# Tail of the attention/routing phase: earlier expert-count matmul, residual adds moved behind the table build, Silu table preload

A Trainium2 kernel in raw Bass, reviewed for correctness before it was run.

## The reference

~~~python
import numpy as np
import jax
import jax.numpy as jnp
def _softmax(x, axis=-1):
    return jax.nn.softmax(x, axis=axis)
def _gelu(x):
    return jax.nn.gelu(x, approximate=True)
def _silu(x):
    return jax.nn.silu(x)
def _sigmoid(x):
    return jax.nn.sigmoid(x)
def _layernorm(x, axis=-1, eps=1e-05):
    m = jnp.mean(x, axis=axis, keepdims=True)
    v = jnp.var(x, axis=axis, keepdims=True)
    return (x - m) / jnp.sqrt(v + eps)
def _scatter_add(tgt, idx, src, axis=0):
    return tgt.at[idx].add(src)
def _segment_sum(src, seg, n):
    return jax.ops.segment_sum(src, seg, n)
kernel_name = 'mk_adaln_d1_jaxref_r4_93bb07'
def setup_inputs(seed: int=0):
    np.random.seed(seed)
    _w = jnp.asarray
    def _L0_attn_setup():
        import jax, jax.numpy as jnp
        import numpy as np
        B, T = (4, 1024)
        D_MODEL, N_HEADS = (256, 16)
        N_SINKS, WINDOW = (4, 128)
        D_HEAD = D_MODEL // N_HEADS
        key = jax.random.key(seed)
        k1, k2, k3, k4, k5 = jax.random.split(key, 5)
        s = D_MODEL ** (-0.5)
        x = jax.random.normal(k1, (B, T, D_MODEL), dtype=jnp.float32)
        Wq = jax.random.normal(k2, (D_MODEL, D_MODEL), dtype=jnp.float32) * s
        Wk = jax.random.normal(k3, (D_MODEL, D_MODEL), dtype=jnp.float32) * s
        Wv = jax.random.normal(k4, (D_MODEL, D_MODEL), dtype=jnp.float32) * s
        Wo = jax.random.normal(k5, (D_MODEL, D_MODEL), dtype=jnp.float32) * s
        return {'x': x, 'Wq': Wq, 'Wk': Wk, 'Wv': Wv, 'Wo': Wo}
    _L0_attn_in = _L0_attn_setup()
    def _L0_ffn_setup():
        import jax, jax.numpy as jnp
        import numpy as np
        H = 256
        M = 128
        E = 16
        TOP_K = 2
        SCALE = 2.5
        NORM_TOPK = True
        B, S = (1, 256)
        def _moe(x, gate_w, w_gate, w_up, w_down, ws_gate, ws_up, ws_down):
            T = x.shape[0]
            shared = jax.nn.silu(x @ ws_gate) * (x @ ws_up) @ ws_down
            scores = jax.nn.sigmoid(x.astype(jnp.float32) @ gate_w.T.astype(jnp.float32))
            topk_w, topk_idx = jax.lax.top_k(scores, TOP_K)
            if NORM_TOPK and TOP_K > 1:
                topk_w = topk_w / (topk_w.sum(-1, keepdims=True) + 1e-20)
            topk_w = topk_w * SCALE
            route = jnp.zeros((T, E), topk_w.dtype).at[jnp.arange(T)[:, None], topk_idx].set(topk_w)
            g = jnp.einsum('th,ehm->etm', x, w_gate)
            u = jnp.einsum('th,ehm->etm', x, w_up)
            eo = jnp.einsum('etm,emh->eth', jax.nn.silu(g) * u, w_down)
            routed = jnp.einsum('te,eth->th', route.astype(x.dtype), eo)
            return routed + shared
        key = jax.random.key(seed)
        ks = jax.random.split(key, 8)
        std = 0.02
        return {'hidden_states': jax.random.normal(ks[0], (B, S, H), jnp.float32), 'gate_w': jax.random.normal(ks[1], (E, H), jnp.float32) * std, 'w_gate': jax.random.normal(ks[2], (E, H, M), jnp.float32) * std, 'w_up': jax.random.normal(ks[3], (E, H, M), jnp.float32) * std, 'w_down': jax.random.normal(ks[4], (E, M, H), jnp.float32) * std, 'ws_gate': jax.random.normal(ks[5], (H, M), jnp.float32) * std, 'ws_up': jax.random.normal(ks[6], (H, M), jnp.float32) * std, 'ws_down': jax.random.normal(ks[7], (M, H), jnp.float32) * std}
    _L0_ffn_in = _L0_ffn_setup()
    _L0_c = _w((lambda *s: np.random.randn(*s).astype(np.float32) * 0.05)(4, 256))
    _L0_wmod = _w((lambda *s: np.random.randn(*s).astype(np.float32) * 0.05)(256, 6 * 256) * 256 ** (-0.5))
    _d = {'L0_attn_x': _L0_attn_in['x'], 'L0_attn_Wq': _L0_attn_in['Wq'], 'L0_attn_Wk': _L0_attn_in['Wk'], 'L0_attn_Wv': _L0_attn_in['Wv'], 'L0_attn_Wo': _L0_attn_in['Wo'], 'L0_ffn_gate_w': _L0_ffn_in['gate_w'], 'L0_ffn_w_gate': _L0_ffn_in['w_gate'], 'L0_ffn_w_up': _L0_ffn_in['w_up'], 'L0_ffn_w_down': _L0_ffn_in['w_down'], 'L0_ffn_ws_gate': _L0_ffn_in['ws_gate'], 'L0_ffn_ws_up': _L0_ffn_in['ws_up'], 'L0_ffn_ws_down': _L0_ffn_in['ws_down'], 'L0_c': _L0_c, 'L0_wmod': _L0_wmod}
    _x0 = _d['L0_attn_x']
    _d['L0_attn_x'] = jax.random.normal(jax.random.fold_in(jax.random.key(seed), 1), (4, 1024, 256), dtype=_x0.dtype)
    del _x0
    return _d
def reference(L0_attn_x, L0_attn_Wq, L0_attn_Wk, L0_attn_Wv, L0_attn_Wo, L0_ffn_gate_w, L0_ffn_w_gate, L0_ffn_w_up, L0_ffn_w_down, L0_ffn_ws_gate, L0_ffn_ws_up, L0_ffn_ws_down, L0_c, L0_wmod):
    def _L0_attn_ref(x, Wq, Wk, Wv, Wo):
        import jax, jax.numpy as jnp
        import numpy as np
        B, T = (4, 1024)
        D_MODEL, N_HEADS = (256, 16)
        N_SINKS, WINDOW = (4, 128)
        D_HEAD = D_MODEL // N_HEADS
        b, t, d = x.shape
        def split_heads(h):
            return h.reshape(b, t, N_HEADS, D_HEAD).transpose(0, 2, 1, 3)
        q = split_heads(x @ Wq)
        k = split_heads(x @ Wk)
        v = split_heads(x @ Wv)
        sink_k, sink_v = (k[:, :, :N_SINKS], v[:, :, :N_SINKS])
        win_k = k[:, :, N_SINKS:][:, :, -WINDOW:]
        win_v = v[:, :, N_SINKS:][:, :, -WINDOW:]
        ctx_k = jnp.concatenate([sink_k, win_k], axis=2)
        ctx_v = jnp.concatenate([sink_v, win_v], axis=2)
        t_ctx = ctx_k.shape[2]
        scale = D_HEAD ** (-0.5)
        logits = jnp.einsum('bhqd,bhkd->bhqk', q, ctx_k) * scale
        rows = jnp.arange(t)[:, None]
        cols = jnp.arange(t_ctx)[None, :]
        mask = cols <= rows + (t_ctx - t)
        logits = jnp.where(mask, logits, -jnp.inf)
        w = jax.nn.softmax(logits, axis=-1)
        w = jnp.where(jnp.isnan(w), jnp.zeros_like(w), w)
        out = jnp.einsum('bhqk,bhkd->bhqd', w, ctx_v)
        out = out.transpose(0, 2, 1, 3).reshape(b, t, d)
        return out @ Wo
    def _L0_ffn_ref(hidden_states, gate_w, w_gate, w_up, w_down, ws_gate, ws_up, ws_down):
        import jax, jax.numpy as jnp
        import numpy as np
        H = 256
        M = 128
        E = 16
        TOP_K = 2
        SCALE = 2.5
        NORM_TOPK = True
        B, S = (1, 256)
        def _moe(x, gate_w, w_gate, w_up, w_down, ws_gate, ws_up, ws_down):
            T = x.shape[0]
            shared = jax.nn.silu(x @ ws_gate) * (x @ ws_up) @ ws_down
            scores = jax.nn.sigmoid(x.astype(jnp.float32) @ gate_w.T.astype(jnp.float32))
            topk_w, topk_idx = jax.lax.top_k(scores, TOP_K)
            if NORM_TOPK and TOP_K > 1:
                topk_w = topk_w / (topk_w.sum(-1, keepdims=True) + 1e-20)
            topk_w = topk_w * SCALE
            route = jnp.zeros((T, E), topk_w.dtype).at[jnp.arange(T)[:, None], topk_idx].set(topk_w)
            g = jnp.einsum('th,ehm->etm', x, w_gate)
            u = jnp.einsum('th,ehm->etm', x, w_up)
            eo = jnp.einsum('etm,emh->eth', jax.nn.silu(g) * u, w_down)
            routed = jnp.einsum('te,eth->th', route.astype(x.dtype), eo)
            return routed + shared
        b, s, h = hidden_states.shape
        x = hidden_states.reshape(-1, h)
        out = _moe(x, gate_w, w_gate, w_up, w_down, ws_gate, ws_up, ws_down)
        return out.reshape(b, s, h)
    x = L0_attn_x
    mod = (_silu(L0_c) @ L0_wmod).reshape(L0_c.shape[0], 6, 1, -1)
    sa, ca, ga, sb, cb, gb = (mod[:, 0], mod[:, 1], mod[:, 2], mod[:, 3], mod[:, 4], mod[:, 5])
    ga = (2 * (ga >= 0) - 1) * jnp.maximum(jnp.abs(ga), 0.25)
    gb = (2 * (gb >= 0) - 1) * jnp.maximum(jnp.abs(gb), 0.25)
    h = _layernorm(x, axis=-1) * (1 + ca) + sa
    x = x + ga * _L0_attn_ref(h, L0_attn_Wq, L0_attn_Wk, L0_attn_Wv, L0_attn_Wo)
    h = _layernorm(x, axis=-1) * (1 + cb) + sb
    x = x + gb * _L0_ffn_ref(h, L0_ffn_gate_w, L0_ffn_w_gate, L0_ffn_w_up, L0_ffn_w_down, L0_ffn_ws_gate, L0_ffn_ws_up, L0_ffn_ws_down)
    return x
_drawn_inputs = setup_inputs
def setup_inputs(seed=0):
    import zlib
    import numpy as np
    out = dict(_drawn_inputs(seed))
    spreads = {}
    factors = {'L0_attn_Wq': 3.3,
     'L0_attn_Wk': 3.25,
     'L0_ffn_gate_w': 8.0,
     'L0_ffn_w_gate': 8.0,
     'L0_ffn_w_up': 8.0,
     'L0_ffn_w_down': 8.0,
     'L0_ffn_ws_gate': 8.0,
     'L0_ffn_ws_up': 8.0,
     'L0_ffn_ws_down': 8.0}
    for name, (base, spread) in spreads.items():
        noise = np.random.default_rng([zlib.crc32(name.encode()), seed]).standard_normal(out[name].shape)
        drawn = base * np.exp(spread * noise) if base else spread * noise
        out[name] = jnp.asarray(drawn.astype(out[name].dtype))
    for name, factor in factors.items():
        out[name] = (out[name] * factor).astype(out[name].dtype)
    return out
~~~

## The kernel before

This version passed the check below.

Parts that the change does not touch are left out, as marked.

~~~python
from contextlib import ExitStack
import concourse.bass as bass
from concourse import mybir
ALU = mybir.AluOpType
ACT = mybir.ActivationFunctionType
AX = mybir.AxisListType
F32 = mybir.dt.float32
BF16 = mybir.dt.bfloat16
I32 = mybir.dt.int32
U32 = mybir.dt.uint32
ds = bass.ds
SP, PE = mybir.EngineType.SP, mybir.EngineType.PE
P = 128
MASKED = -1e30
EPS = 1e-5
SATURATED = 16.6355
UNROLL = 4
SPARE = 2 * UNROLL
def bass_adaln_attention_moe(nc, x, wq, wk, wv, wo, gate_w, w_gate, w_up, w_down, ws_gate, ws_up,
                             ws_down, cond, w_mod, out):
    B, T, D = x.shape
    NE, _, M = w_gate.shape
    H, SINKS, WINDOW = 16, 4, 128
    DH = D // H
    SCALE = DH ** -0.5
    TOPK, ROUTE_SCALE = 2, 2.5
    C = D // P
    CH = H // C
    HG = H // 4
    TPB = T // P
    TILES = B * TPB
    GROUP = 4
    GPB = TPB // GROUP
    CAP = B * T // P + 1
    MAX_TILES = (B * T * TOPK - NE) // P + NE
    MAX_TILES += -MAX_TILES % UNROLL
    MIN_TILES = B * T * TOPK // P
    TABLE = MAX_TILES + UNROLL
    ROWS = (NE * CAP + SPARE) * P
    NB = B * SINKS
    DA = DH + 1
    DX = D + 2
    PAD = 2.0 ** 20
    NR = NE + 2 * M
    assert WINDOW == P and D == 2 * P and M == P and H * SINKS == 64
    with ExitStack() as ctx:
        def sb(name, shape, dt=F32):
            return ctx.enter_context(nc.sbuf_tensor(name, shape, dt))
        def sem(name):
            return ctx.enter_context(nc.semaphore(name))
        slots = nc.dram_tensor("slots", (ROWS, DX), F32, kind="Internal").ap()
        ys = nc.dram_tensor("ys", (TOPK * B * T + TABLE * P, D), F32, kind="Internal").ap()
        mod_rows_out = nc.dram_tensor("mod_rows_out", (B, 4 * D), F32, kind="Internal").ap()
        bank = [ctx.enter_context(nc.psum_tensor(f"bank{i}", [P, 512], F32)) for i in range(8)]
        ident = sb("ident", [P, P])
        ident_b = sb("ident_b", [P, P], BF16)
        before_b = sb("before_b", [P, P], BF16)
        ones_b = sb("ones_b", [P, P], BF16)
        causal_b = sb("causal_b", [P, P], BF16)
        small_mask_b = sb("small_mask_b", [NB, B * H * SINKS], BF16)
# ... lines 61 to 94 left out
        GA, SB_, CB, GB = range(4)
        NORMED = slice(0, 2), slice(2, TPB - 1), slice(TPB - 1, TPB)
# ... lines 97 to 101 left out
        PT_BANK = 6, 6, 4, 6, 5
# ... lines 103 to 152 left out
        hot = sb("hot", [P, TOPK, GROUP, NE])
        mask_b = sb("mask_b", [P, GROUP, NE], BF16)
        mask_sum = sb("mask_sum", [P, NE])
        counted_b = sb("counted_b", [P, 2, NE], BF16)
        place = sb("place", [P, GROUP, NE])
        at_place = sb("at_place", [P, TOPK, GROUP, NE])
        slot_f = sb("slot_f", [P, TOPK, GROUP])
        slot_i = sb("slot_i", [P, TOPK, TPB], I32)
        val_all = sb("val_all", [P, TOPK, TILES])
        e_neg = sb("e_neg", [P, TOPK * TILES])
        score = sb("score", [P, TOPK, TILES])
        total = sb("total", [P, TILES])
        w_tok = sb("w_tok", [P, TOPK * TILES])
        steps_no = sb("steps_no", [P, TABLE])
        row_no = sb("row_no", [P, CAP - 1])
        n_e = sb("n_e", [P, NE])
        over = sb("over", [P, NE, CAP - 1])
        nt_e = sb("nt_e", [P, NE])
        ones_row = sb("ones_row", [P, NE])
        end_e = sb("end_e", [P, NE])
        tile_e = sb("tile_e", [P, TABLE])
        jump = sb("jump", [1, NE])
        past = wmod_flat[:, 0:TABLE * NE].rearrange("p (t e) -> p t e", e=NE)
        past_jump = wmod_flat[0:1, TABLE * NE:2 * TABLE * NE].rearrange("p (t e) -> p t e", e=NE)
        past_rows = sb("past_rows", [1, TABLE])
        n_over = sb("n_over", [1, MAX_TILES // UNROLL])
        n_fours = sb("n_fours", [1, 1])
        tab = sb("tab", [1, 2 * TABLE], I32)
        misc = sb("misc", [1, NE + 1], I32)
        xt = p_flat[:, 0:UNROLL * DX].rearrange("p (k d) -> p k d", d=DX)
        pt_flat = pt_win[:].rearrange("p h n -> p (h n)")
        y_sb = pt_flat[:, 0:UNROLL * D].rearrange("p (k d) -> p k d", d=D)
        row_f = sb("row_f", [P, UNROLL])
        row_all = sb("row_all", [P, TABLE], I32)
        row_i = sb("row_i", [P, UNROLL], I32)
        QUAD = 4
        RING = NE * C * 2 * M // (QUAD * TOPK * D)
        got = w_gu[:].rearrange("p (t n d) -> p t n d", n=TOPK, d=D)
        names = """
        ld_cond ld_wmod ld_small ld_wqk ld_wv ld_ws ld_exp x_small pad_dmas
        const setup_t cond_ready mod_ps mod_rows mod_ready col_ps
        col_ready mod_out mod_in sm_gate_ps sm_gate_sb
        sm_veps sm_rs sm_xnr sm_chain sm_hr sm_proj sm_vps sm_kqr sm_vr sm_log sm_sub sm_exp sm_ptp sm_ptr
        sm_ops sm_or sm_otp sm_otr sm_out sm_done
        at_ch at_xn at_xnt at_h at_q at_k at_v at_qs at_ks at_vs at_log at_sub
        at_exp at_pt at_pts at_o at_on at_ot at_ots at_out at_x
        ln_ch ln_veps ln_rstd h_cent h_ready wsd_ready
        tr_ps tr_sb gu_ps tanh_ready act_ch act_ready aps_ready act_t_sb y_ps y_added lg_ready top_ch rt_ch masks rank_ps
        rank_read slots_ready
        cnt_ps tb tables row_copied waited_apart e_ready part_ready both_ready gated_ready out_ready saved
        """.split()
        S = {n: sem(n) for n in names}
        ld_x = [sem(f"ld_x{b}") for b in range(B)]
        (xt_in, ex_tr_ps, ex_ht, ex_gu_ps, ex_silu, ex_act_sb, ex_at_ps, ex_at_sb, ex_y_ps, ex_y_sb, row_ready,
         y_out, got_in) = [
# ... lines 208 to 323 left out
        def _(pool):
# ... lines 325 to 357 left out
            c.done(pool.affine_select(out=before_b[:], in_=before_b[:], pattern=[[-1, P]], compare_op=ALU.is_ge,
                                      fill=1.0, base=0, channel_multiplier=1))
            c.done(pool.memset(ones_b[:], 1.0))
            c.done(pool.memset(v_aug[:], 1.0))
            c.done(pool.memset(counted_b[:], 0.0))
            c.done(pool.memset(pads[:], 0.0))
            c.done(pool.memset(pads[:, D:D + 1], PAD))
            c.done(pool.iota(token2[:], pattern=[[2 * P, TILES]], base=0, channel_multiplier=2,
                             allow_small_or_imprecise_dtypes=True))
            c.done(pool.iota(pad_row[:], pattern=[[P, TABLE]], base=TOPK * B * T, channel_multiplier=1,
                             allow_small_or_imprecise_dtypes=True))
            c.done(pool.memset(ones_row[:], 1.0))
            c.done(pool.iota(expert_no[:], pattern=[[1, NE]], base=0, channel_multiplier=0,
                             allow_small_or_imprecise_dtypes=True))
            c.done(pool.iota(expert_row[:], pattern=[[CAP * P, NE]], base=0, channel_multiplier=0,
                             allow_small_or_imprecise_dtypes=True))
            c.done(pool.iota(steps_no[:], pattern=[[1, TABLE]], base=0, channel_multiplier=0,
                             allow_small_or_imprecise_dtypes=True))
            c.done(pool.iota(row_no[:], pattern=[[P, CAP - 1]], base=0, channel_multiplier=0,
                             allow_small_or_imprecise_dtypes=True))
            assert c.n == N_CONST
            def rsqrt(b, n, r):
# ... lines 380 to 394 left out
            for b in range(B):
                rsqrt(b, 1, NORMED[1])
                if b > 0:
                    pool.wait_ge(S["slots_ready"], b * GPB)
                    scatter(GROUP)
                    scatter(GROUP + 1)
                    pool.wait_ge(S["y_ps"], b * TPB)
                pool.tensor_tensor(wsd_gated[:], wsd_sb[:], mbc(b, GB), ALU.mult).then_inc(S["wsd_ready"], 1)
                if b > 0:
                    scatter(GROUP + 2)
                    scatter(GROUP + 3)
                pool.wait_ge(S["slots_ready"], b * GPB + 1)
                scatter(0)
                if b + 1 < B:
# ... lines 409 to 412 left out
                scatter(3)
            pool.wait_ge(S["slots_ready"], B * GPB)
            for j in range(GROUP, TPB):
                scatter(j)
# ... lines 417 to 438 left out
        def _(act):
# ... lines 440 to 444 left out
            act.wait_ge(S["ld_cond"], 16)
            act.activation(cond_act[:], cond_in[:], ACT.Silu).then_inc(S["cond_ready"], 1)
            act.wait_ge(S["setup_t"], 1)
            copy(cond_t[:].rearrange("p c b -> p (c b)"), bank[0][:, 0:C * B]).then_inc(S["cond_ready"], 1)
# ... lines 449 to 505 left out
                    elif j == 5:
                        act.wait_ge(S["at_ot"], b + 1)
                        copy(o_t[:].rearrange("p c n -> p (c n)"), bank[6][:, 0:D]).then_inc(S["at_ots"], 1)
                    if b or j >= 2:
                        act_copy(b, j)
                    h_copy(b, j)
                    if j == 0:
                        second_keys(b, range(3, CH))
                        act.wait_ge(S["at_v"], b + 1)
                        copy(v_aug[:, :, 0:DH], bank[6][:, 0:D].rearrange("p (h s) -> p h s", s=DH))\
                            .then_inc(S["at_vs"], 1)
                    elif j == 1:
                        at_exp(b, 0)
                    elif j == 2:
                        at_exp(b, 1)
                        at_exp(b, 2)
                    elif j == 3:
                        at_exp(b, 3)
                        at_exp(b, 4)
                        at_probs(b, 2)
            tanh(B, 0)
            act_copy(B, 0)
            act_copy(B, 1)
            act.wait_ge(S["tables"], 1)
            pad_experts(act, mybir.EngineType.Activation, NE // 2)
            act.activation(e_neg[:], val_all[:].rearrange("p k t -> p (k t)"), ACT.Exp, scale=-1.0)\
                .then_inc(S["e_ready"], 1)
            act.wait_ge(S["tables"], 2)
            last4, fours = tile_count(act)
            def ex_h(k, n):
                act.wait_ge(ex_tr_ps[k], n)
                copy(ht[:, k, :, :].rearrange("p c n -> p (c n)"), bank[k % 2][:, 0:D]).then_inc(ex_ht[k], 1)
            def ex_s(k, n):
                act.wait_ge(ex_gu_ps[k], n)
                act.activation(sg[:, k, :], bank[2 + k % 2][:, 0:M], ACT.Silu).then_inc(ex_silu[k], 1)
            ex_h(0, 1)
            for k in range(UNROLL):
                ex_h((k + 1) % UNROLL, 1 if k < UNROLL - 1 else 2)
                ex_s(k, 1)
            with act.Fori(1, fours) as u:
                n = act.snap(u + 1)
                for k in range(UNROLL - 1):
                    ex_h(k + 1, n)
                    ex_s(k, n)
                ex_h(0, n + 1)
                ex_s(UNROLL - 1, n)
            for t in range(TILES):
                q, k = t // QUAD, t % (RING * QUAD)
                act.wait_ge(got_in[q % RING], 16 * (q // RING + 1))
                act.activation(got[:, k, 0, :], got[:, k, 0, :], ACT.Copy, scale=w_tok[:, t:t + 1])\
                    .then_inc(S["part_ready"], 1)
        @block.tensor
        def _(pe):
            mm = nc.tensor.matmul
            def transpose(o, i):
                n = i.shape[0]
# ... lines 562 to 574 left out
            for s in range(2 * C):
                for k in range(C):
                    last = mm(bank[2][:, s * B:(s + 1) * B], wmod_sb[:, k, s * P:(s + 1) * P], cond_t[:, k, :],
                              start=(k == 0), stop=(k == C - 1))
            last.then_inc(S["col_ps"], 1)
# ... lines 580 to 583 left out
            for n in (1, 2):
                for k in range(C):
                    last = mm(bank[4 + n][0:B, :], cond_t[:, k, :], wmod_sb[:, k, n * 2 * D:(n + 1) * 2 * D],
                              start=(k == 0), stop=(k == C - 1))
            last.then_inc(S["mod_ps"], 1)
# ... lines 589 to 593 left out
            for n, w in enumerate((wk_sb, wq_sb)):
                for c in range(C):
                    o = (n * C + c) * NB
                    for k in range(C):
                        last = mm(bank[1][:, o:o + NB], w[:, k, c * P:(c + 1) * P],
                                  sm_h[:, k, n, :, :].rearrange("p b i -> p (b i)"), start=(k == 0),
                                  stop=(k == C - 1))
# ... lines 601 to 603 left out
            for b in range(B):
                for k in range(C):
                    last = mm(bank[2 + b // 2][0:H * SINKS, (b % 2) * D:(b % 2 + 1) * D],
                              sm_hrep[:, (k * B + b) * H * SINKS:(k * B + b + 1) * H * SINKS], wv_sb[:, k, :],
                              start=(k == 0), stop=(k == C - 1))
            last.then_inc(S["sm_vps"], 1)
            pe.wait_ge(S["mod_ready"], 1)
            pe.wait_ge(S["const"], N_CONST)
            mm(bank[6][0:NB, 0:D], pick_rows[:], mod[:, 2 * D:3 * D], start=True, stop=True)\
                .then_inc(S["sm_gate_ps"], 1)
            pe.wait_ge(S["sm_kqr"], 1 + C)
            logits = bank[4][0:NB, 0:B * H * SINKS].rearrange("q (b h k) -> q b h k", b=B, h=H)
            mm(bank[4][0:NB, 0:B * H * SINKS], ident_b[0:NB, 0:NB], small_mask_b[:], start=True, stop=False,
               skip_group_check=True)
            for c in range(C):
                last = mm(logits.rearrange("q b (c i) k -> q c i b k", c=C)[:, c], sm_q_t[:, c, :],
                          sink_kt[:, c, :, :].rearrange("p i (b k) -> p i b k", b=B), start=False,
                          stop=(c == C - 1), skip_group_check=True)
            last.then_inc(S["sm_log"], 1)
            pe.wait_ge(S["sm_exp"], 1)
# ... lines 624 to 630 left out
            for b in range(B):
                last = mm(bank[6][0:NB, 0:H * DA], sm_pt[:, b, :], sink_v[:, b * H * DA:(b + 1) * H * DA],
                          start=(b == 0), stop=(b == B - 1))
            last.then_inc(S["sm_ops"], 1)
# ... lines 635 to 641 left out
            for k in range(C):
                last = mm(bank[7][0:NB, 0:D], sm_ot[:, k, :], wo_sb[:, k, :], start=(k == 0), stop=(k == C - 1))
            last.then_inc(S["sm_out"], 1)
            pe.wait_ge(S["ld_ws"], 48)
            def at_qkv(b):
                pe.wait_ge(S["at_h"], b * C + C)
                for w, c, o, s in ((wk_sb, 0, bank[5][:, 0:P], "at_k"), (wq_sb, 0, bank[4][:, 0:P], None),
                                   (wq_sb, 1, bank[4][:, P:2 * P], None), (wk_sb, 1, bank[4][:, 2 * P:3 * P], "at_q")):
                    for k in range(C):
                        last = mm(o, w[:, k, c * P:(c + 1) * P], at_ht[:, k, :], start=(k == 0), stop=(k == C - 1))
                    if s:
                        last.then_inc(S[s], 1)
                for k in range(C):
                    last = mm(bank[6][:, 0:D], at_ht[:, k, :], wv_sb[:, k, :], start=(k == 0), stop=(k == C - 1))
                last.then_inc(S["at_v"], 1)
            def at_sinks(b):
                pe.wait_ge(S["at_qs"], b * 2 + 1)
                for c in range(C):
                    last = mm(bank[7][:, c * CH * SINKS:(c + 1) * CH * SINKS], qt[:, c, :],
                              sink_kt[:, c, :, ds(b * SINKS, SINKS)], start=True, stop=True)
                last.then_inc(S["at_log"], 1)
            def at_logits(b, g):
# ... lines 664 to 666 left out
                if g == 0:
                    pe.wait_ge(S["at_ks"], b + 1)
                    pe.wait_ge(S["at_qs"], b * 2 + 2)
                mm(o, ident_b[:], causal_b[:].unsqueeze(1).to_broadcast([P, 4, P]), start=True, stop=False,
                   skip_group_check=True)
                c, i = divmod(4 * g, CH)
                mm(o, qt[:, c, :], kt_bd[:, c, i:i + 4, :].rearrange("p i n -> p (i n)"), start=False, stop=True,
                   skip_group_check=True).then_inc(S["at_log"], 1)
            def at_probs_t(b, g):
                (wait_apart if g == HG else type(pe).wait_ge)(pe, S["at_exp"], b * (HG + 1) + g + 1)
# ... lines 677 to 685 left out
            def at_values(b):
                wait_apart(pe, S["at_pts"], b * (HG + 1) + HG + 1)
                mm(bank[7][:, 0:H * DA], pt_sink[:], sink_v[:, ds(b * (H * DA), H * DA)], start=True, stop=False,
                   skip_group_check=True)
                for h in range(H):
                    last = mm(bank[7][:, h * DA:(h + 1) * DA], pt_win[:, h, :], v_aug[:, h, :], start=False,
                              stop=(h == H - 1), skip_group_check=True)
                last.then_inc(S["at_o"], 1)
            def at_out_t(b):
# ... lines 695 to 699 left out
            def at_project(b):
                pe.wait_ge(S["at_ots"], b + 1)
                for k in range(C):
                    last = mm(bank[5][:, 0:D], o_t[:, k, :], wo_sb[:, k, :], start=(k == 0), stop=(k == C - 1))
                last.then_inc(S["at_out"], 1)
            def tr(b, j):
# ... lines 706 to 709 left out
            def gate_up(b, j, first=False):
# ... lines 711 to 714 left out
                for k in range(C):
                    last = mm(bank[1][:, 0:NR], ht[:, (j - 1) % UNROLL, k, :], w_route[:, k, :],
                              start=(k == 0), stop=(k == C - 1))
                last.then_inc(S["gu_ps"], 1)
# ... lines 719 to 723 left out
            def down(b, j, first=False):
# ... lines 725 to 729 left out
                if j == 2 or j == GROUP + 2:
                    pe.wait_ge(S["rank_read"], b * GPB + j // GROUP)
                mm(bank[3][:, 0:D], act_t[:, (j - 3) % UNROLL, :], wsd_gated[:], start=True, stop=True)\
                    .then_inc(S["y_ps"], 1)
            def rank(b, j):
                g = 1 if j == 1 else 0
                pe.wait_ge(S["masks"], b * GPB + 1 - g)
                pe.wait_ge(S["y_added"], b * TPB + j - 3)
                o = bank[3][:, D:D + GROUP * NE]
                mm(o, ones_b[:], counted_b[:, g, :].unsqueeze(1).to_broadcast([P, GROUP, NE]), start=True,
                   stop=False, skip_group_check=True)
                last = mm(o, before_b[:], mask_b[:].rearrange("p t e -> p (t e)"), start=False, stop=False,
                          skip_group_check=True)
                for i in range(GROUP - 1):
                    last = mm(bank[3][:, D + (i + 1) * NE:D + GROUP * NE], ones_b[:],
                              mask_b[:, i:i + 1, :].to_broadcast([P, GROUP - 1 - i, NE]), start=False,
                              stop=(i == GROUP - 2), skip_group_check=True)
                last.then_inc(S["rank_ps"], 1)
            for b in range(B):
# ... lines 749 to 763 left out
                        at_logits(b, 3)
                        at_probs_t(b, 1)
                    elif j == 4:
                        at_probs_t(b, 3)
                        at_probs_t(b, 4)
                    elif j == 5:
                        at_out_t(b)
                    if before or j >= 2:
                        act_tr(b, j, b == 0)
                    if (before and j == 1) or j == GROUP + 1:
                        rank(b, j)
                    if j == 5:
                        at_project(b)
                    elif j == TPB - 1 and b + 1 < B:
                        at_tr(b + 1)
                    tr(b, j)
                    if before or j >= 3:
                        down(b, j, b == 0)
                    if j == 3:
                        at_probs_t(b, 2)
                    elif j == 4:
                        at_values(b)
            gate_up(B, 0)
            act_tr(B, 0)
            down(B, 0)
            act_tr(B, 1)
            rank(B, 1)
            down(B, 1)
            down(B, 2)
            pe.wait_ge(S["rank_read"], B * GPB)
            pe.wait_ge(S["rt_ch"], RT_CH * GPB * B)
            mm(bank[0][:, 0:NE], ones_b[:], counted_b[:, 0, :], start=True, stop=True).then_inc(S["cnt_ps"], 1)
            pe.wait_ge(S["tables"], 2)
            pe.wait_ge(S["ld_exp"], 16 * (2 * C + 1))
            last4, fours = tile_count(pe)
            def ex_tr(k, n):
                pe.wait_ge(xt_in[k], n * 16)
                for c in range(C):
                    last = transpose(bank[k % 2][:, c * P:(c + 1) * P], xt[:, k, c * P:(c + 1) * P])
                last.then_inc(ex_tr_ps[k], 1)
            def ex_gu(k, e, n):
                pe.wait_ge(ex_ht[k], n)
                for c in range(C):
                    last = mm(bank[2 + k % 2][:, 0:2 * M], ht[:, k, c, :], w_gu[:, ds(e + c * NE * 2 * M, 2 * M)],
                              start=(c == 0), stop=(c == C - 1))
                last.then_inc(ex_gu_ps[k], 1)
            def ex_at(k, n):
                pe.wait_ge(ex_act_sb[k], n)
                transpose(bank[4 + k % 2][:, 0:P], act_sb[:, k, :]).then_inc(ex_at_ps[k], 1)
            def ex_dn(k, e, n):
                pe.wait_ge(ex_at_sb[k], n)
                mm(bank[6 + k % 2][:, 0:D], act_t[:, k, :], w_dn[:, ds(e, D)], start=True, stop=True)\
                    .then_inc(ex_y_ps[k], 1)
            e = table(PE, 0, UNROLL, (NE - 1) * 2 * M)
            ex_tr(0, 1)
            for k in range(UNROLL):
                ex_tr((k + 1) % UNROLL, 1 if k < UNROLL - 1 else 2)
                ex_gu(k, e[k], 1)
                if k >= 1:
# ... lines 823 to 838 left out
        def _(dve):
# ... lines 840 to 842 left out
            def at_norm(b, at):
                at.done(v.bn_stats(at_stats[:], xcols(b * TPB + TPB - 1)), alone=True)
                at.done(v.bn_aggr(at_mv[:], at_stats[:]))
                v.tensor_scalar(at_rs[:, 0:1], at_mv[:, 1:2], EPS, None, ALU.add).then_inc(S["ln_veps"], 1)
# ... lines 847 to 904 left out
            def activation(b, j):
# ... lines 906 to 917 left out
                v.max_index(top_i[:, k, :], top_v[:, k, :], logit[:, k, :]).then_inc(S["top_ch"], 1)
            def add_y(b, j):
                dve.wait_ge(S["y_ps"], b * TPB + j - 2)
                x = xcols(b * TPB + j - 3)
                v.tensor_tensor(x, x, bank[3][:, 0:D], ALU.add).then_inc(S["y_added"], 1)
            def chosen(b, j):
                first = b * TPB + j - GROUP
                g = 1 if j == 0 else 0
                r = slice(g * GROUP, (g + 1) * GROUP)
                rt = Chain(dve, S["rt_ch"], b, GPB * RT_CH, -g * RT_CH)
                dve.wait_ge(S["top_ch"], b * (2 * TPB) + 2 * j)
                v.tensor_copy(val_all[:, :, ds(first, GROUP)], top_v[:, r, 0:TOPK].rearrange("p t k -> p k t"))\
                    .then_inc(S["rt_ch"], 1)
                rt.n += 1
                rt.done(v.tensor_copy(top_if[:], top_i[:, r, 0:TOPK]))
# ... lines 933 to 935 left out
                for col, src in ((D, token2[:, ds(first, GROUP)]), (D + 1, top_if[:, :, 0])):
                    v.tensor_copy(h_sb[:, r, col], src).then_inc(S["rt_ch"], 1)
                    rt.n += 1
                v.tensor_tensor(mask_b[:], hot[:, 0, :, :], hot[:, 1, :, :], ALU.add).then_inc(S["masks"], 1)
                dve.wait_ge(S["masks"], b * GPB + 1 - g)
                rt.done(v.tensor_reduce(mask_sum[:], mask_b[:].rearrange("p t e -> p e t"), AX.X, ALU.add))
                return rt
            def placed(b, j, rt):
                g = 1 if j == 1 else 0
                dve.wait_ge(S["rank_ps"], b * GPB + 1 - g)
                wait_apart(dve, S["y_ps"], b * TPB + j - 2)
                v.tensor_tensor(place[:], bank[3][:, D:D + GROUP * NE].rearrange("p (t e) -> p t e", e=NE),
                                expert_row[:].unsqueeze(1).to_broadcast([P, GROUP, NE]), ALU.add)\
                    .then_inc(S["rank_read"], 1)
                rt.done(v.tensor_tensor(counted_b[:, 1 - g, :], counted_b[:, g, :], mask_sum[:], ALU.add))
                dve.wait_ge(S["rank_read"], b * GPB + 1 - g)
                for n in range(TOPK):
                    rt.done(v.tensor_tensor(at_place[:, n, :, :], place[:], hot[:, n, :, :], ALU.mult))
# ... lines 954 to 1042 left out
            for b in range(B):
                first = b == 0
                h_tile(b, 0, first)
                if not first:
                    add_y(b - 1, 7)
                    activation(b, 0)
                at_keys(b)
# ... lines 1050 to 1052 left out
                if not first:
                    add_y(b, 0)
                else:
                    dve.wait_ge(S["x_small"], 16 * B)
# ... lines 1057 to 1061 left out
                if not first:
                    placed(b, 1, rt)
                    add_y(b, 1)
                at_less_max(b, 1, at)
                activation(b, 2)
                at_less_max(b, 2, at)
                h_tile(b, 3, first)
                if not first:
                    add_y(b, 2)
                activation(b, 3)
                at_less_max(b, 3, at)
                at_sinks_less_max(b)
                h_tile(b, 4, first)
                add_y(b, 3)
                activation(b, 4)
                rt = chosen(b, 4)
                h_tile(b, 5, first)
                add_y(b, 4)
                at_normalise(b, at)
                activation(b, 5)
                h_tile(b, 6, first)
                at_add(b, at)
                placed(b, 5, rt)
                add_y(b, 5)
                activation(b, 6)
                if b + 1 < B:
                    dve.wait_ge(ld_x[b + 1], 16)
                    at_norm(b + 1, at)
                    norm_stats(b + 1, 0, ln)
                dve.wait_ge(S["at_x"], b + 1)
                norm_stats(b, 2, ln)
                if b + 1 < B:
                    at_xn(b + 1)
                h_tile(b, 7, first)
                add_y(b, 6)
                if b + 1 < B:
                    at_modulate(b + 1)
                activation(b, 7)
                if b + 1 < B:
                    norm_stats(b + 1, 1, ln)
            add_y(B - 1, 7)
            activation(B, 0)
            add_y(B, 0)
            rt = chosen(B, 0)
            placed(B, 1, rt)
            add_y(B, 1)
            add_y(B, 2)
            dve.wait_ge(S["cnt_ps"], 1)
            dve.wait_ge(S["slots_ready"], B * GPB)
            tb = Chain(dve, S["tb"])
            tb.done(v.tensor_copy(n_e[:], bank[0][:, 0:NE]))
            v.tensor_tensor(misc[:, 0:NE], n_e[0:1, :], expert_row[0:1, :], ALU.add).then_inc(S["tables"], 1)
            tb.done(v.tensor_tensor(over[:], n_e[:].unsqueeze(2).to_broadcast([P, NE, CAP - 1]),
                                    row_no[:].unsqueeze(1).to_broadcast([P, NE, CAP - 1]), ALU.is_gt))
            tb.done(v.tensor_reduce(nt_e[:], over[:], AX.X, ALU.add))
            tb.done(v.tensor_tensor_scan(end_e[:], ones_row[:], nt_e[:], 0.0, ALU.mult, ALU.add))
            tb.done(v.tensor_scalar(jump[:], nt_e[0:1, :], -float(P), float(CAP * P), ALU.mult, ALU.add))
            tb.done(v.tensor_tensor(past, steps_no[:].unsqueeze(2).to_broadcast([P, TABLE, NE]),
                                    end_e[:].unsqueeze(1).to_broadcast([P, TABLE, NE]), ALU.is_ge))
            tb.done(v.tensor_tensor(past_jump, past[0:1, :, :], jump[:].unsqueeze(1).to_broadcast([1, TABLE, NE]),
                                    ALU.mult))
            tb.done(v.tensor_reduce(past_rows[:], past_jump, AX.X, ALU.add))
            tb.done(v.tensor_reduce(tile_e[:], past, AX.X, ALU.add))
            tb.done(v.tensor_tensor(n_over[:], end_e[0:1, NE - 1:NE].to_broadcast([1, MAX_TILES // UNROLL]),
                                    steps_no[0:1, 0:MAX_TILES:UNROLL], ALU.is_gt))
            tb.done(v.tensor_scalar(tile_e[:], tile_e[:], float(NE - 1), None, ALU.min))
            tb.done(v.tensor_reduce(n_fours[:], n_over[:], AX.X, ALU.add))
            tb.done(v.tensor_scalar(tab[:, 0:TABLE], tile_e[0:1, :], float(2 * M), None, ALU.mult))
            tb.done(v.scalar_tensor_tensor(tab[:, TABLE:2 * TABLE], steps_no[0:1, :], float(P), past_rows[:], ALU.mult,
                                           ALU.add))
            v.tensor_scalar(misc[:, NE:NE + 1], n_fours[:], -1.0, None, ALU.add).then_inc(S["tables"], 1)
            dve.wait_ge(S["e_ready"], 1)
            sc = score[:].rearrange("p k t -> p (k t)")
            tb.done(v.tensor_scalar(e_neg[:], e_neg[:], 1.0, None, ALU.add))
            tb.done(v.reciprocal(sc, e_neg[:]))
            tb.done(v.tensor_tensor(total[:], score[:, 0, :], score[:, 1, :], ALU.add))
            tb.done(v.tensor_scalar(total[:], total[:], 1e-20, None, ALU.add))
            tb.done(v.reciprocal(total[:], total[:]))
            for n in range(TOPK):
                tb.done(v.scalar_tensor_tensor(w_tok[:, n * TILES:(n + 1) * TILES], score[:, n, :], ROUTE_SCALE,
                                              total[:], ALU.mult, ALU.mult))
            dve.wait_ge(S["tables"], 2)
            last4, fours = tile_count(dve)
            def ex_act(k, n):
                dve.wait_ge(ex_silu[k], n)
                v.tensor_tensor(act_sb[:, k, :], bank[2 + k % 2][:, M:2 * M], sg[:, k, :], ALU.mult)\
                    .then_inc(ex_act_sb[k], 1)
            def ex_at(k, n):
                dve.wait_ge(ex_at_ps[k], n)
                v.tensor_copy(act_t[:, k, :], bank[4 + k % 2][:, 0:P]).then_inc(ex_at_sb[k], 1)
            def ex_y(k, n, stored):
                dve.wait_ge(ex_y_ps[k], n)
                if stored is not None:
                    dve.wait_ge(y_out[k], stored * 16)
                v.tensor_copy(y_sb[:, k, :], bank[6 + k % 2][:, 0:D]).then_inc(ex_y_sb[k], 1)
            def rows(t, k, n):
                dve.wait_ge(xt_in[k], n * 16)
                v.scalar_tensor_tensor(row_f[:, k:k + 1], xt[:, k, D + 1:DX], tile_e[:, ds(t, 1)],
                                       xt[:, k, D:D + 1], ALU.not_equal, ALU.add).then_inc(row_ready[k], 1)
# ... lines 1161 to 1164 left out
                k, n = t % UNROLL, t // UNROLL + 1
                rows(t, k, n)
                ex_act(k, n)
                if t >= 1:
                    ex_at((t - 1) % UNROLL, (t - 1) // UNROLL + 1)
                if t >= 2:
                    ex_y((t - 2) % UNROLL, (t - 2) // UNROLL + 1, 1 if t - 2 >= UNROLL else None)
            with dve.Fori(2, fours) as u:
                n = dve.snap(u + 1)
                for k in range(UNROLL):
                    rows(u * UNROLL + k, k, n)
                    ex_act(k, n)
                    ex_at((k - 1) % UNROLL, n if k >= 1 else u)
                    ex_y((k - 2) % UNROLL, n if k >= 2 else u, u if k >= 2 else u - 1)
            ex_at(UNROLL - 1, fours)
            ex_y(UNROLL - 2, fours, last4)
            ex_y(UNROLL - 1, fours, last4)
            for t in range(TILES):
                k = t % (RING * QUAD)
                dve.wait_ge(S["part_ready"], t + 1)
                v.scalar_tensor_tensor(got[:, k, 1, :], got[:, k, 1, :], w_tok[:, t + TILES:t + TILES + 1],
                                       got[:, k, 0, :], ALU.mult, ALU.add).then_inc(S["both_ready"], 1)
                dve.wait_ge(S["both_ready"], t + 1)
                v.tensor_tensor(got[:, k, 0, :], got[:, k, 1, :], mbc(t // TPB, GB), ALU.mult)\
                    .then_inc(S["gated_ready"], 1)
N_CONST = 31
RT_CH = 11
_INS = ["L0_attn_x", "L0_attn_Wq", "L0_attn_Wk", "L0_attn_Wv", "L0_attn_Wo", "L0_ffn_gate_w", "L0_ffn_w_gate",
        "L0_ffn_w_up", "L0_ffn_w_down", "L0_ffn_ws_gate", "L0_ffn_ws_up", "L0_ffn_ws_down", "L0_c", "L0_wmod"]
_OUTS = [((4, 1024, 256), "float32")]
def kernel(**inputs):
    import numpy as _np
    import concourse.bacc as _bacc
    from concourse import mybir as _mybir
    from concourse.bass_utils import run_bass_kernel_spmd as _run
    nc = _bacc.Bacc("TRN2", target_bir_lowering=False, num_devices=1)
    arrays, args = {}, []
    for name in _INS:
        a = _np.ascontiguousarray(inputs[name])
        arrays[f"in_{name}_dram"] = a
        args.append(nc.dram_tensor(f"in_{name}_dram", a.shape, _mybir.dt.from_np(a.dtype), kind="ExternalInput").ap())
    for i, (shape, dtype) in enumerate(_OUTS):
        dt = _mybir.dt.from_np(_np.dtype(dtype))
        args.append(nc.dram_tensor(f"out_{i}_dram", shape, dt, kind="ExternalOutput").ap())
    bass_adaln_attention_moe(nc, *args)
    r = _run(nc, [arrays], core_ids=[0])
    got = tuple(r.results[0][f"out_{i}_dram"] for i in range(len(_OUTS)))
    return got[0]
~~~

## The change

The change shortens the serial stretch between the last routing group and the expert loop. The tensor engine issues the matmul that sums tokens per expert as soon as `counted_b` is final, instead of after the last two shared-expert down-projections and the whole routing chain. The vector engine can then start on the tile tables sooner, and of the two remaining `add_y` calls the first fills a slot inside that work and the second follows it. A one-element Silu on the scalar engine brings in the activation table before the expert loop needs it.

~~~diff
--- before.py
+++ after.py
@@ -176,8 +176,9 @@
         past_jump = wmod_flat[0:1, TABLE * NE:2 * TABLE * NE].rearrange("p (t e) -> p t e", e=NE)
         past_rows = sb("past_rows", [1, TABLE])
         n_over = sb("n_over", [1, MAX_TILES // UNROLL])
         n_fours = sb("n_fours", [1, 1])
+        silu_first = sb("silu_first", [1, 1])
         tab = sb("tab", [1, 2 * TABLE], I32)
         misc = sb("misc", [1, NE + 1], I32)
         xt = p_flat[:, 0:UNROLL * DX].rearrange("p (k d) -> p k d", d=DX)
         pt_flat = pt_win[:].rearrange("p h n -> p (h n)")
@@ -529,8 +530,9 @@
             act.wait_ge(S["tables"], 1)
             pad_experts(act, mybir.EngineType.Activation, NE // 2)
             act.activation(e_neg[:], val_all[:].rearrange("p k t -> p (k t)"), ACT.Exp, scale=-1.0)\
                 .then_inc(S["e_ready"], 1)
+            act.activation(silu_first[:], ones_row[0:1, 0:1], ACT.Silu)
             act.wait_ge(S["tables"], 2)
             last4, fours = tile_count(act)
             def ex_h(k, n):
                 act.wait_ge(ex_tr_ps[k], n)
@@ -787,13 +789,12 @@
             act_tr(B, 0)
             down(B, 0)
             act_tr(B, 1)
             rank(B, 1)
+            pe.wait_ge(S["rt_ch"], RT_CH * GPB * B - AFTER_COUNTED)
+            mm(bank[0][:, 0:NE], ones_b[:], counted_b[:, 0, :], start=True, stop=True).then_inc(S["cnt_ps"], 1)
             down(B, 1)
             down(B, 2)
-            pe.wait_ge(S["rank_read"], B * GPB)
-            pe.wait_ge(S["rt_ch"], RT_CH * GPB * B)
-            mm(bank[0][:, 0:NE], ones_b[:], counted_b[:, 0, :], start=True, stop=True).then_inc(S["cnt_ps"], 1)
             pe.wait_ge(S["tables"], 2)
             pe.wait_ge(S["ld_exp"], 16 * (2 * C + 1))
             last4, fours = tile_count(pe)
             def ex_tr(k, n):
@@ -1103,15 +1104,14 @@
             activation(B, 0)
             add_y(B, 0)
             rt = chosen(B, 0)
             placed(B, 1, rt)
-            add_y(B, 1)
-            add_y(B, 2)
             dve.wait_ge(S["cnt_ps"], 1)
             dve.wait_ge(S["slots_ready"], B * GPB)
             tb = Chain(dve, S["tb"])
             tb.done(v.tensor_copy(n_e[:], bank[0][:, 0:NE]))
             v.tensor_tensor(misc[:, 0:NE], n_e[0:1, :], expert_row[0:1, :], ALU.add).then_inc(S["tables"], 1)
+            add_y(B, 1)
             tb.done(v.tensor_tensor(over[:], n_e[:].unsqueeze(2).to_broadcast([P, NE, CAP - 1]),
                                     row_no[:].unsqueeze(1).to_broadcast([P, NE, CAP - 1]), ALU.is_gt))
             tb.done(v.tensor_reduce(nt_e[:], over[:], AX.X, ALU.add))
             tb.done(v.tensor_tensor_scan(end_e[:], ones_row[:], nt_e[:], 0.0, ALU.mult, ALU.add))
@@ -1129,8 +1129,9 @@
             tb.done(v.tensor_scalar(tab[:, 0:TABLE], tile_e[0:1, :], float(2 * M), None, ALU.mult))
             tb.done(v.scalar_tensor_tensor(tab[:, TABLE:2 * TABLE], steps_no[0:1, :], float(P), past_rows[:], ALU.mult,
                                            ALU.add))
             v.tensor_scalar(misc[:, NE:NE + 1], n_fours[:], -1.0, None, ALU.add).then_inc(S["tables"], 1)
+            add_y(B, 2)
             dve.wait_ge(S["e_ready"], 1)
             sc = score[:].rearrange("p k t -> p (k t)")
             tb.done(v.tensor_scalar(e_neg[:], e_neg[:], 1.0, None, ALU.add))
             tb.done(v.reciprocal(sc, e_neg[:]))
@@ -1188,8 +1189,9 @@
                 v.tensor_tensor(got[:, k, 0, :], got[:, k, 1, :], mbc(t // TPB, GB), ALU.mult)\
                     .then_inc(S["gated_ready"], 1)
 N_CONST = 31
 RT_CH = 11
+AFTER_COUNTED = 3
 _INS = ["L0_attn_x", "L0_attn_Wq", "L0_attn_Wk", "L0_attn_Wv", "L0_attn_Wo", "L0_ffn_gate_w", "L0_ffn_w_gate",
         "L0_ffn_w_up", "L0_ffn_w_down", "L0_ffn_ws_gate", "L0_ffn_ws_up", "L0_ffn_ws_down", "L0_c", "L0_wmod"]
 _OUTS = [((4, 1024, 256), "float32")]
 def kernel(**inputs):
~~~

## The check

The check is the build for the chip, then a run in the instruction-level simulator with its race detector on. The run must end, and the outputs must be finite and agree with the reference within bounds. The ways it can end:

A. it passes
B. a data race: two accesses to the same memory (SBUF, PSUM or DRAM) that nothing orders, a PSUM bank conflict among them
C. a semaphore race: a wait that different increments can meet, or an increment or clear that is not ordered with a wait and can change what the wait sees
D. deadlock or hang: instructions wait on each other for ever, whether the build finds the cycle, the simulator stops, or the run times out
E. NaN or inf turns up in an output or on the way
F. wrong values: finite, but they differ from the reference by more than the check allows
G. a read of memory that was never written or still holds another tile's data, or an access out of bounds
H. the build refuses the kernel: no space, an operand or instruction that the hardware rules do not allow, or a check of the builder such as low-precision accumulation
I. the chip stops the program with an error

## The review, before the run

**Count matmul against `placed(B, 1)` (least trusted).** The new tensor-engine order is `rank(B, 1)`, wait `rt_ch >= RT_CH * GPB * B - AFTER_COUNTED`, count matmul, `down(B, 1)`, `down(B, 2)`.

With B = 4, GPB = 2 and RT_CH = 11, the wait is for 88 - 3 = 85. Seven groups give 77, so it needs eight increments from the last group.
- In `chosen`: the `val_all` copy, `top_if`, two for `hot` (inferred from the omitted lines), two `h_sb` columns and `mask_sum` make seven.
- In `placed`: `counted_b` is the eighth. Two `at_place` products and one omitted slot step make the last three.

So AFTER_COUNTED = 3 is the right count, and 85 means that `counted_b[:, 0, :]` is written.

What must happen before that write? `placed` runs in this order on the vector engine:
- `dve.wait_ge(S["rank_ps"], b * GPB + 1 - g)`, which is 8 and is met by `rank(B, 1)`;
- `wait_apart(dve, S["y_ps"], b * TPB + j - 2)`, which is 32 + 1 - 2 = 31;
- the read of `bank[3]` into `place`;
- only then the `counted_b` add that carries increment 85.

Only `down` increments `y_ps`, once per call. The loop gives 5 for b = 0 (j = 3..7) and 8 for each of b = 1..3, so 29. `down(B, 0)` makes 30, and `down(B, 1)` makes 31. The indexing agrees elsewhere: `add_y(B, 2)` waits for 32, and `down` at j = 2 waits for `rank_read`, so `placed` is meant to read between `down(B, 1)` and `down(B, 2)`.

`down(B, 1)` now stands after the new wait. The tensor engine waits for `rt_ch` 85 while `rt_ch` stays at 84. The vector engine waits for `y_ps` 31 while `y_ps` stays at 30. Each engine issues in program order, so neither can pass.

The body of `wait_apart` is omitted. It is called interchangeably with `wait_ge` in `at_probs_t`, and here it keeps the vector read of `bank[3]` clear of the tensor write by `down(B, 1)`. It must therefore block. The old order worked because both downs preceded the `rt_ch` wait.

The remaining engines cannot break the cycle. The scalar engine waits for `tables` 1, which comes after `cnt_ps`. GpSimd waits for the final `slots_ready`, which comes after `placed`. The Trainium skill's "Debugging Trainium Hangs" lists such an unsatisfiable set of waits first among hang causes.

**Bank 0.** Its last earlier user is `tr(B-1, 7)`. `gate_up(B, 0)` consumes the `ht` copied out of it, so the bank is free. `act_tr` cannot sensibly share it, because `tr` runs between `act_tr` and `down`. Safe by inference.

**Dropped `rank_read` wait.** The count matmul touches bank 0, not bank 3. `down(B, 2)` still waits for `rank_read` 8. Safe.

**Moved `add_y` calls.** `add_y(B, 1)` needs `y_ps` 31 and `add_y(B, 2)` needs 32. `down(B, 2)` needs the earlier add so that `bank[3]` is free, and that add precedes `tables` 2. With the count matmul ahead of `down(B, 2)`, these moves alone form no cycle. The adds touch x columns only and do not disturb the `tb` operands.

**`silu_first`.** It is a fresh [1, 1] tile that nobody reads. `ones_row` is set by GpSimd within the N_CONST group, and the scalar engine is past `tables` 1, which follows the tensor engine's `const` wait. Shapes, dtype and partition are ordinary. The Trainium skill's "ScalarE: Activation LUTs" supports the purpose: a switch to another table set costs about 2.7 µs.

**Numerics.** The same counts are summed and the arithmetic is unchanged.

**Remedy.** Put the new wait and matmul after `down(B, 1)` and before `down(B, 2)`. The `y_ps` wait is then met, and the matmul still moves earlier.

Chances: A 4%, B 3%, C 1%, D 90%, E 0.3%, F 0.7%, G 0.4%, H 0.4%, I 0.2%.

Forecast: D

## The result

The version deadlocked.

~~~text
DeadlockException: Deadlock detected!
simulate(): machine quiescent with 9 timeline(s) still parked — deadlock:
  core 0 I-112: parked on SemWait { wait: SyncWait { sync_type: semaphore, id: 187, ant_name: Some("tables"), wait_mode: sem_ge_imm, wait_value: Some(1), wait_reg: None }, receive_overhead_ns: 0 }
  core 0 I-1233: parked on SemWait { wait: SyncWait { sync_type: semaphore, id: 187, ant_name: Some("tables"), wait_mode: sem_ge_imm, wait_value: Some(1), wait_reg: None }, receive_overhead_ns: 4 }
  core 0 I-2295: parked on DeviceAcquire { device: Engine { engine: PE, component: WAIT_STAGE }, role: OTHER, parts: DeviceParts { mask: 65535, mode: 0 } }
  core 0 I-2295: parked on SemWait { wait: SyncWait { sync_type: semaphore, id: 180, ant_name: Some("rt_ch"), wait_mode: sem_ge_imm, wait_value: Some(85), wait_reg: None }, receive_overhead_ns: 29 }
  core 0 I-2297: parked on DeviceAcquire { device: Engine { engine: PE, component: WAIT_STAGE }, role: OTHER, parts: DeviceParts { mask: 65535, mode: 0 } }
  core 0 I-3643: parked on SemWait { wait: SyncWait { sync_type: semaphore, id: 176, ant_name: Some("y_ps"), wait_mode: sem_ge_imm, wait_value: Some(31), wait_reg: None }, receive_overhead_ns: 7 }
  core 0 I-3644: parked on DeviceAcquire { device: Engine { engine: DVE, component: WAIT_STAGE }, role: OTHER, parts: DeviceParts { mask: 65535, mode: 0 } }
  core 0 I-3646: parked on DeviceAcquire { device: Engine { engine: DVE, component: WAIT_STAGE }, role: OTHER, parts: DeviceParts { mask: 65535, mode: 0 } }
  core 0 I-614: parked on SemWait { wait: SyncWait { sync_type: semaphore, id: 184, ant_name: Some("slots_ready"), wait_mode: sem_ge_imm, wait_value: Some(8), wait_reg: None }, receive_overhead_ns: 8 }
  Core 0: DVE waits for PE, PE waits for DVE.
  The program has branches, so an instruction said to be still to come may never run.
  Core 0: DVE is stuck at I-3643 (TensorTensor, kernel.py:948): y_ps (Sem176) is 30 and must be >= 31. PE I-2298 (Matmult, kernel.py:734) would add 1, but comes 2 instructions after I-2295, where PE is stuck; 1 more instruction would add to it.
  Core 0: PE is stuck at I-2295 (Matmult, kernel.py:794): rt_ch (Sem180) is 84 and must be >= 85. DVE I-3644 (TensorTensor, kernel.py:951) would add 1, but comes 1 instruction after I-3643, where DVE is stuck; 3 more instructions would add to it.
  Core 0: SP is stuck at I-112 (TensorLoad, kernel.py:230): tables (Sem187) is 0 and must be >= 1. DVE I-3658 (TensorTensor, kernel.py:1112) would add 1, but comes 9 instructions after I-3643, where DVE is stuck; 1 more instruction would add to it.
[cut]
~~~

## The repair

A later version passed the same check. Against the failing version:

~~~diff
--- before.py
+++ after.py
@@ -784,21 +784,21 @@
                     if j == 3:
                         at_probs_t(b, 2)
                     elif j == 4:
                         at_values(b)
             gate_up(B, 0)
             act_tr(B, 0)
             down(B, 0)
             act_tr(B, 1)
             rank(B, 1)
+            down(B, 1)
             pe.wait_ge(S["rt_ch"], RT_CH * GPB * B - AFTER_COUNTED)
             mm(bank[0][:, 0:NE], ones_b[:], counted_b[:, 0, :], start=True, stop=True).then_inc(S["cnt_ps"], 1)
-            down(B, 1)
             down(B, 2)
             pe.wait_ge(S["tables"], 2)
             pe.wait_ge(S["ld_exp"], 16 * (2 * C + 1))
             last4, fours = tile_count(pe)
             def ex_tr(k, n):
                 pe.wait_ge(xt_in[k], n * 16)
                 for c in range(C):
                     last = transpose(bank[k % 2][:, c * P:(c + 1) * P], xt[:, k, c * P:(c + 1) * P])
                 last.then_inc(ex_tr_ps[k], 1)
@@ -937,24 +937,24 @@
                 for col, src in ((D, token2[:, ds(first, GROUP)]), (D + 1, top_if[:, :, 0])):
                     v.tensor_copy(h_sb[:, r, col], src).then_inc(S["rt_ch"], 1)
                     rt.n += 1
                 v.tensor_tensor(mask_b[:], hot[:, 0, :, :], hot[:, 1, :, :], ALU.add).then_inc(S["masks"], 1)
                 dve.wait_ge(S["masks"], b * GPB + 1 - g)
                 rt.done(v.tensor_reduce(mask_sum[:], mask_b[:].rearrange("p t e -> p e t"), AX.X, ALU.add))
                 return rt
             def placed(b, j, rt):
                 g = 1 if j == 1 else 0
+                rt.done(v.tensor_tensor(counted_b[:, 1 - g, :], counted_b[:, g, :], mask_sum[:], ALU.add))
                 dve.wait_ge(S["rank_ps"], b * GPB + 1 - g)
                 wait_apart(dve, S["y_ps"], b * TPB + j - 2)
                 v.tensor_tensor(place[:], bank[3][:, D:D + GROUP * NE].rearrange("p (t e) -> p t e", e=NE),
                                 expert_row[:].unsqueeze(1).to_broadcast([P, GROUP, NE]), ALU.add)\
                     .then_inc(S["rank_read"], 1)
-                rt.done(v.tensor_tensor(counted_b[:, 1 - g, :], counted_b[:, g, :], mask_sum[:], ALU.add))
                 dve.wait_ge(S["rank_read"], b * GPB + 1 - g)
                 for n in range(TOPK):
                     rt.done(v.tensor_tensor(at_place[:, n, :, :], place[:], hot[:, n, :, :], ALU.mult))
                 rt.done(v.tensor_reduce(slot_f[:], at_place[:], AX.X, ALU.add))
                 r = slice(g * GROUP, (g + 1) * GROUP)
                 v.tensor_copy(slot_i[:, :, r], slot_f[:]).then_inc(S["slots_ready"], 1)
             dve.wait_ge(S["ld_small"], 48 * B)
             ch = Chain(dve, S["sm_chain"])
             ch.done(v.bn_stats(sm_stats[:], sm_in))
@@ -1123,20 +1123,20 @@
             tb.done(v.tensor_reduce(past_rows[:], past_jump, AX.X, ALU.add))
             tb.done(v.tensor_reduce(tile_e[:], past, AX.X, ALU.add))
             tb.done(v.tensor_tensor(n_over[:], end_e[0:1, NE - 1:NE].to_broadcast([1, MAX_TILES // UNROLL]),
                                     steps_no[0:1, 0:MAX_TILES:UNROLL], ALU.is_gt))
             tb.done(v.tensor_scalar(tile_e[:], tile_e[:], float(NE - 1), None, ALU.min))
             tb.done(v.tensor_reduce(n_fours[:], n_over[:], AX.X, ALU.add))
             tb.done(v.tensor_scalar(tab[:, 0:TABLE], tile_e[0:1, :], float(2 * M), None, ALU.mult))
             tb.done(v.scalar_tensor_tensor(tab[:, TABLE:2 * TABLE], steps_no[0:1, :], float(P), past_rows[:], ALU.mult,
                                            ALU.add))
+            add_y(B, 2)
             v.tensor_scalar(misc[:, NE:NE + 1], n_fours[:], -1.0, None, ALU.add).then_inc(S["tables"], 1)
-            add_y(B, 2)
             dve.wait_ge(S["e_ready"], 1)
             sc = score[:].rearrange("p k t -> p (k t)")
             tb.done(v.tensor_scalar(e_neg[:], e_neg[:], 1.0, None, ALU.add))
             tb.done(v.reciprocal(sc, e_neg[:]))
             tb.done(v.tensor_tensor(total[:], score[:, 0, :], score[:, 1, :], ALU.add))
             tb.done(v.tensor_scalar(total[:], total[:], 1e-20, None, ALU.add))
             tb.done(v.reciprocal(total[:], total[:]))
             for n in range(TOPK):
                 tb.done(v.scalar_tensor_tensor(w_tok[:, n * TILES:(n + 1) * TILES], score[:, n, :], ROUTE_SCALE,
~~~

## Which parts matter

Each of these was run through the same check:

- the repair without its part at lines 793 to 795 (from `pe.wait_ge(S["rt_ch"], RT_CH * GPB * B - AFTER_COUNTED)`) of the failing version: passed the check
- only the part of the repair at lines 793 to 795 (from `pe.wait_ge(S["rt_ch"], RT_CH * GPB * B - AFTER_COUNTED)`) of the failing version: failed with a data race ("PsumBankConflict: PSUM bank conflict (core 0): PE WRITE(bank3) and the earlier DVE READ(bank3) both use PSUM bank 3, partitions 0-31, and nothing orders them: the earlier instruction is DVE instruction #601 and engine PE is only synchronized with DVE instructions through #600. Two engines may not access one 2048-byte PSUM bank within the same 32-partition quadrant at the same time, reads included and whether or not their bytes overlap (here partitions 0-127 on DVE and 0-127 on PE): the bank is one single-ported RAM per partition and the hardware does not")
- only the part of the repair at lines 946 to 946 (from `dve.wait_ge(S["rank_ps"], b * GPB + 1 - g)`) of the failing version: failed with a data race ("RaceCondition: Single-core race (core 0) / READ(top_if) without proper synchronization with prior op WRITE(top_if) which is DVE instruction #188, but this READ is only synchronized with DVE instructions through #187. / Prior Instruction I-2896 : DVE TensorCopy out=[dt.float32@top_if_set:[[8, 128], [1, 8]]] in=[dt.uint32@top_i_set+32:[[64, 128], [8, 4], [1, 2]]]  update:S[rt_ch]++1")
- the repair without its part at lines 951 to 951 (from `rt.done(v.tensor_tensor(counted_b[:, 1 - g, :], counted_b[:, g, :], ma`) of the failing version: failed with a data race ("RaceCondition: Single-core race (core 0) / READ(top_if) without proper synchronization with prior op WRITE(top_if) which is DVE instruction #188, but this READ is only synchronized with DVE instructions through #187. / Prior Instruction I-2896 : DVE TensorCopy out=[dt.float32@top_if_set:[[8, 128], [1, 8]]] in=[dt.uint32@top_i_set+32:[[64, 128], [8, 4], [1, 2]]]  update:S[rt_ch]++1")
- the repair without its part at lines 1132 to 1133 (from `v.tensor_scalar(misc[:, NE:NE + 1], n_fours[:], -1.0, None, ALU.add).t`) of the failing version: failed with a data race ("PsumBankConflict: PSUM bank conflict (core 0): PE WRITE(bank3) and the earlier DVE READ(bank3) both use PSUM bank 3, partitions 0-31, and nothing orders them: the earlier instruction is DVE instruction #601 and engine PE is only synchronized with DVE instructions through #600. Two engines may not access one 2048-byte PSUM bank within the same 32-partition quadrant at the same time, reads included and whether or not their bytes overlap (here partitions 0-127 on DVE and 0-127 on PE): the bank is one single-ported RAM per partition and the hardware does not")
- only the part of the repair at lines 951 to 951 (from `rt.done(v.tensor_tensor(counted_b[:, 1 - g, :], counted_b[:, g, :], ma`) of the failing version: deadlocked, as before

## Why

**The fault.** Two engines wait on each other across `rank(B, 1)` and `placed(B, 1)`.

On the tensor engine the order is:
- `rank(B, 1)`;
- `pe.wait_ge(S["rt_ch"], RT_CH * GPB * B - AFTER_COUNTED)`, which is 11 * 2 * 4 - 3 = 85, and the count matmul it guards (I-2295);
- `down(B, 1)`, whose matmul is I-2298.

On the vector engine, inside `placed`, the order is:
- the `rank_ps` wait and `wait_apart(dve, S["y_ps"], b * TPB + j - 2)`, which is 32 + 1 - 2 = 31, ahead of the `place` read of `bank[3]` (I-3643);
- the `counted_b` add (I-3644), the eighth `rt_ch` increment of this group, which would bring the count from 84 to 85 (the seven earlier groups give 77).

By then `y_ps` is 5 + 8 + 8 + 8 from the loop plus one from `down(B, 0)`, so 30. The 31st is behind the tensor engine's wait, and the 85th `rt_ch` increment is behind the vector engine's wait. The tool prints these values: `y_ps` 30 against 31, `rt_ch` 84 against 85. The waits on `tables` and `slots_ready` follow from this. In the earlier version both downs came before the `rt_ch` wait, so there was no cycle.

AFTER_COUNTED itself is correct. The tool counts three more `rt_ch` instructions after the add.

**What removes the deadlock.** Two parts of the repair each do so.
- Lines 793 to 795 put `down(B, 1)` before the wait. Run alone, this part gets past the deadlock and then fails with a data race.
- The add moved from line 951 to line 946 depends on nothing from this round of tensor work. The 85th increment then comes before the `y_ps` wait. The repair without lines 793 to 795 passed, so this move breaks the cycle too, and lines 793 to 795 are not needed beside it.

Both are cures: they remove the circular order and weaken no wait that protects data.

**A second fault behind the first.** The change also moved `add_y(B, 2)` below the second `tables` increment. That add reads `bank[3]`. The tensor engine waits for `tables` 2 and then enters the expert loop, where `ex_gu` writes `bank[2 + k % 2]`, which is bank 3 for odd `k`. Nothing orders the read before that write.

Without lines 1132 to 1133 the repair fails with `PsumBankConflict`: the tensor engine is synchronized through vector instruction #600 and the read is #601. Putting `add_y(B, 2)` ahead of the increment cures it. The message names no source line for the pair; `ex_gu` as the writer is read from the code.

**Runs of half the move.** Line 946 alone, or the repair without line 951, leaves two adds, so each group makes 12 increments against RT_CH = 11. After the first group `rt_ch` is 12 where the next group's chain counts from 11, so the wait for `top_if` is met one increment early. The reported `top_if` race fits that, on the second group's rows (`top_i_set+32`). Line 951 alone deletes the add. Its deadlock message is not printed, so it may stand at another wait. These runs show only that both halves belong together.

**Not settled.** Lines 793 to 795 with lines 1132 to 1133 look sufficient from the code, but not run. The move of the add without lines 1132 to 1133 and 793 to 795 is also not run. The Silu preload and the move of `add_y(B, 1)` stay in the repaired version and play no part.

## On a chip

The chip would hang as well: each semaphore increment lies behind a wait on the other engine, and the Trainium skill's "TensorE: Matmul & The Clock Gate" says matmuls start and finish in program order and the vector engine's queue is strict FIFO. The bank 3 conflict behind it would also be a hazard on hardware by the tool's own message, which describes the bank as one single-ported RAM per partition.

## The review in hindsight

The forecast of D was right, and the deciding step was to order both engines' lines and count: `y_ps` 30 against 31 and `rt_ch` 84 against 85. The tool printed those numbers and the same two instructions.

The review has a real flaw in "Moved `add_y` calls". It closed that item with "These moves alone form no cycle. The adds touch x columns only", checking for a cycle, for the x operands, and for `bank[3]` between `add_y(B, 1)` and `down(B, 2)`, but not for `bank[3]` after `add_y(B, 2)`, which reads it as its second input. After the change `add_y(B, 2)` stands below `.then_inc(S["tables"], 1)`, the tensor engine passes on `pe.wait_ge(S["tables"], 2)`, and `ex_gu` writes `bank[2 + k % 2]`. Those three printed lines show that the wait for `tables` 2 does not protect the read, and the bank 3 conflict in the runs fits that nothing else does.

The proposed remedy therefore fell short. It is the repair's lines 793 to 795, and that part alone failed with the bank 3 conflict.

## What to carry to other kernels

When a wait is moved earlier on one engine, list what that engine still has to issue after it, and check that the increment it waits for does not lie behind a wait on one of those items. When a read is moved past a semaphore increment, ask which engine used that increment as proof that the read was done, and what it writes next, PSUM banks included. A deadlock can hide a second fault, so check every moved line and not only the one that stops the run. An increment moved within a counted chain must leave the count per group equal to the constant that later waits use (here RT_CH): with more increments later waits are met early, and with fewer they may not be met at all.
